# A change to a kernel

A Trainium2 kernel in raw Bass. Each change is traced through the code before it is run; then its result is given, and at the end why.

## The inputs

From the reference program:

~~~python
kernel_name = 'mk_xattn_ffn_d1_seqx_r4_ae64a7'
~~~

The reference program's inputs, by name, type and shape:

~~~text
x: float32 [4, 512, 512]
ctx_1024: float32 [4, 512, 256]
L0_xattn_in_proj_w: float32 [512, 256]
L0_xattn_conv_w: float32 [512, 1, 4]
L0_xattn_conv_b: float32 [512]
L0_xattn_x_proj_w: float32 [48, 512]
L0_xattn_dt_proj_w: float32 [512, 16]
L0_xattn_dt_proj_b: float32 [512]
L0_xattn_A_log: float32 [512, 16]
L0_xattn_D: float32 [512]
L0_ffn_factors: float32 [8, 512, 512]
L0_ffn_bias: float32 [512]
~~~

## The kernel

This version passes the check below. Parts that the changes do not touch are left out, as marked.

~~~python
from contextlib import ExitStack
import concourse.bass as bass
from concourse import mybir
ALU = mybir.AluOpType
ACT = mybir.ActivationFunctionType
F32 = mybir.dt.float32
BF16 = mybir.dt.bfloat16
P = 128
BATCH, L, DM = 4, 512, 256
DI, N, TAPS, RANK = 512, 16, 4, 16
KB = DI // P
CB = DM // P
FR = 8
PAIRS = N // 2
STEPS = BATCH * KB
EPS = 1e-5
H_RING = 8
BC_ROW = 32
BIAS_ROWS = (0, 64, 96)
WARM_UP = 32
SCALE_SLOTS = (4, 5, 6, 7)
MEAN, VAR, NORM, TURN, EVAC, LAYER, FINAL = range(7)
RAW_STATS = {8: ((12, 4), (12, 6), (12, 7)), 9: ((13, 3), (13, 4), (13, 5)),
             10: ((13, 6), (13, 7), (14, 2)), 11: ((14, 3), (14, 4), (14, 5))}
RAW_LAYER = {8: (13, 4), 9: (14, -1), 10: (14, 4), 11: (15, -1)}
RAW_FINAL = {8: (13, 7), 9: (14, 3), 10: (14, 7), 11: (15, 3)}
RAW_BIAS = {8: (13, 3), 9: (14, 1), 10: (14, 4), 11: (15, 2)}
W_ORDER = ((2, 0), (2, 1), (2, 2), (3, 3), (2, 3), (3, 0), (3, 1), (3, 2))
W_STEP = (10, 10, 11, 11, 12, 13, 14, 15)
POLY_BELOW = 2.0 ** -7
RESET = 1e28
SLOWEST = -1e-25
POOL_C = (0, 2, 4)
SUM_ORDER = (1, 0, 3, 2, 5, 4, 6, 7)
C_LAG = 3
SQ_SCALE = 3.0 ** -0.5
def build(nc, x, ctxT, w_inT, channel, x_projT, dt_wT, factors, bias, out):
    bc_dram = nc.dram_tensor("bc_scratch", (BATCH, 2 * N, L), F32, kind="Internal").ap()
    with ExitStack() as ctx:
        def sb(name, shape, dt=F32):
            return ctx.enter_context(nc.sbuf_tensor(name, shape, dt))
        def ps(name, shape):
            return ctx.enter_context(nc.psum_tensor(name, shape, F32))
        def sem(name):
            return ctx.enter_context(nc.semaphore(name))
        ident = sb("ident", [P, P])
# ... lines 47 to 49 left out
        w_in = sb("w_in", [P, CB, DI])
# ... lines 51 to 55 left out
        w_x = sb("w_x", [P, KB, 2 * N + BC_ROW])
# ... lines 57 to 59 left out
        ctx_sb = sb("ctx_sb", [P, CB, L])
        x1 = sb("x1", [P, BATCH * KB * DI])
        b_rep = sb("b_rep", [P, PAIRS, 2, L])
        c_rep = sb("c_rep", [P, PAIRS, 2, L])
        dt_low = sb("dt_low", [BC_ROW + 2 * N, L])
        bc = dt_low
# ... lines 66 to 71 left out
        l_dt = sb("l_dt", [P, L])
        q_dt = sb("q_dt", [P, L])
        dt = sb("dt", [P, 2, L])
        dtu = sb("dtu", [P, 2, L])
# ... lines 76 to 81 left out
        bias_row = xn
# ... lines 83 to 87 left out
        eps_col, sq_col, below_col, above_col = (cols[:, i:i + 1] for i in range(4))
        dA = ps("dA", [P, 2, 2, L])
        y = ps("y", [P, L])
        work0 = ps("work0", [P, L])
        work1 = ps("work1", [P, L])
        work2 = ps("work2", [P, L])
        w_x_landed, w_dt_landed, bias_landed, ch_landed = (
            sem(f"{n}_landed") for n in ("w_x", "w_dt", "bias", "ch"))
        w_in_landed = [sem(f"w_in_landed{c}") for c in range(CB)]
        first_ctx_landed = [sem(f"first_ctx_landed{c}") for c in range(CB)]
        ctx_landed = sem("ctx_landed")
        x_landed = sem("x_landed")
        ident_zero = sem("ident_zero")
        ident_ready = sem("ident_ready")
# ... lines 102 to 113 left out
        conv = sem("conv")
        u_done = sem("u_done")
        mulb_first = sem("mulb_first")
# ... lines 117 to 119 left out
        bc_evac = sem("bc_evac")
        dtl_evac = sem("dtl_evac")
        bc_stored = sem("bc_stored")
        b_landed = [sem(f"b_landed{j}") for j in range(PAIRS)]
        c_landed = [sem(f"c_landed{j}") for j in range(PAIRS)]
        d_mm, d_relu, d_abs, d_exp, d_sq, d_far, d_ln, d_poly, d_log, d_dt, d_dtu = (
            sem(f"d_{n}") for n in ("mm", "relu", "abs", "exp", "sq", "far", "ln", "poly", "log", "dt", "dtu"))
        y_init = sem("y_init")
        exp_done = sem("exp_done")
        mulb = sem("mulb")
# ... lines 130 to 152 left out
        def x1_block(b, k):
            return x1[:, bass.ds(b * (KB * DI) + k * DI, DI)]
        first_banks = [work0, work1, work2, y]
        z_bank = [work2[:], work1[:], dA[:, 0, 0, :], dA[:, 0, 1, :]]
        conv_order = [(n, i) for m in (0, 2) for i in range(1, TAPS) for n in (m, m + 1)]
        conv_order += [(n, i) for n in range(KB, STEPS) for i in range(1, TAPS)]
        def conv_count(n, i=TAPS - 1):
            return conv_order.index((n, i)) + 1
        def blocks_at(part, s, at):
            early = {t: ((t + KB, 4), (t + KB, 6), (t + KB, 7), (t + KB + 1, 0), (t + KB + 1, 4),
                         (t + KB + 2, -1), (t + KB + 2, 2)) for t in range(2 * KB)}
            if part <= NORM:
                early.update(RAW_STATS)
            return [t for t, parts in early.items() if parts[part] == (s, at)]
        def turned_by(s):
            return sum(at <= s for at in W_STEP)
        def w_at(s):
            return [w for w, at in zip(W_ORDER, W_STEP) if at == s]
        def rows_T(b, k):
            return x1_block(0, k) if b == 2 else acc[:, k, :]
        def on_pool(p):
            return p % PAIRS in POOL_C
        def pool_products(p):
            return sum(on_pool(q) for q in range(p + 1))
        def dve_products(p):
            return p + 1 - pool_products(p)
        def wait_product(eng, p):
            if on_pool(p):
                eng.wait_ge(pmulc, pool_products(p))
            else:
                eng.wait_ge(mulc, dve_products(p))
        def sums_to_free(p):
            return p // PAIRS * PAIRS + SUM_ORDER.index(p % PAIRS) + 1
        def dt_bank(n):
            return y if n == 0 else work2
        def x1_columns(b, k):
            return x1[:, bass.ds(b * (KB * DI), KB * DI)].rearrange("p (t d) -> p t d", t=KB)[:, :, k * P:(k + 1) * P]
        block = ctx.enter_context(nc.Block())
        @block.sync
        def _(sp):
            for c in range(CB):
                sp.dma_start(ctx_sb[:, c, :], ctxT[c * P:(c + 1) * P, 0, :]).then_inc(first_ctx_landed[c], 16)
                sp.dma_start(w_in[:, c, :], w_inT[c * P:(c + 1) * P, :]).then_inc(w_in_landed[c], 16)
            sp.dma_start(chan[:], channel.rearrange("(k p) t -> p k t", p=P)).then_inc(ch_landed, 16)
            sp.wait_ge(pads_ready, 1)
            for row in BIAS_ROWS:
                sp.dma_start(bias_row[row:row + 1, :], bias).then_inc(bias_landed, 16)
            sp.dma_start(w_x[:], x_projT.rearrange("(k p) e -> p k e", p=P)).then_inc(w_x_landed, 16)
            sp.dma_start(w_dt[0:RANK + 1, :], dt_wT).then_inc(w_dt_landed, 16)
            def load_x(b):
                if b > 0:
                    sp.wait_ge(x_landed, b * 16)
                sp.dma_start(x1[:, b * KB * DI:(b + 1) * KB * DI].rearrange("p (t d) -> p t d", t=KB),
                             x[b].rearrange("(t p) d -> p t d", p=P)).then_inc(x_landed, 16)
            load_x(0)
            sp.wait_ge(in_mm, KB)
            sp.dma_start(ctx_sb[:], ctxT[:, 1, :].rearrange("(c p) l -> p c l", p=P)).then_inc(ctx_landed, 16)
            load_x(1)
            def spread_bc(b):
                sp.wait_ge(bc_evac, b + 1)
                sp.dma_start(bc_dram[bass.ds(b, 1)].rearrange("b n l -> (b n) l"),
                             bc[BC_ROW:BC_ROW + 2 * N, :]).then_inc(bc_stored, 16)
                sp.wait_ge(bc_stored, (b + 1) * 16)
                rows = bc_dram[bass.ds(b, 1)].rearrange("b n l -> b (n l)")
                for j in range(PAIRS + 1):
                    if j < PAIRS:
                        if b > 0:
                            sp.wait_ge(mulb, b * (KB * PAIRS) - PAIRS + j + 1)
                        sp.dma_start(b_rep[:, j].rearrange("p i l -> p (i l)"),
                                     rows[:, 2 * j * L:(2 * j + 2) * L].to_broadcast([P, 2 * L])
                                     ).then_inc(b_landed[j], 16)
                    if j > 0:
                        if b > 0:
                            wait_product(sp, b * (KB * PAIRS) - PAIRS + j - 1)
                        sp.dma_start(c_rep[:, j - 1].rearrange("p i l -> p (i l)"),
                                     rows[:, (N + 2 * j - 2) * L:(N + 2 * j) * L].to_broadcast([P, 2 * L])
                                     ).then_inc(c_landed[j - 1], 16)
            def store(b, k):
                if b < BATCH - 2:
                    sp.wait_ge(t_final, b * KB + k + 1)
                elif b < BATCH - 1:
                    sp.wait_ge(r_final, k + 1)
                else:
                    sp.wait_ge(z_final, k + 1)
                sp.dma_start(out[bass.ds(b, 1), k * P:(k + 1) * P, :].rearrange("b p d -> (b p) d"),
                             x1_block(b, k)).then_inc(first_stored if b == 0 else out_stored, 16)
# ... lines 239 to 261 left out
            for k in range(KB):
                store(BATCH - 1, k)
            sp.wait_ge(first_stored, KB * 16)
            sp.wait_ge(out_stored, (STEPS - KB) * 16)
        @block.tensor
        def _(pe):
            def in_proj(bank, k, first=False):
                for c in range(CB):
                    if first:
                        pe.wait_ge(first_ctx_landed[c], 16)
                        pe.wait_ge(w_in_landed[c], 16)
                    mm = pe.matmul(bank[:], w_in[:, c, k * P:(k + 1) * P], ctx_sb[:, c, :],
                                   start=(c == 0), stop=(c == CB - 1))
                mm.then_inc(in_mm, 1)
            def x_proj(b):
                for k in range(KB):
                    if b == 0:
                        pe.wait_ge(u_done, k + 1)
                    mm = pe.matmul(work2[0:2 * N + BC_ROW, :], w_x[:, k, :], u[:, b % 2, k, :], start=(k == 0),
                                   stop=(k == KB - 1))
                mm.then_inc(x_mm, 1)
            def dt_proj(n):
                if n >= 2:
                    pe.wait_ge(d_dt, n)
                pe.matmul(dt_bank(n)[:], w_dt[0:BC_ROW, n % KB * P:(n % KB + 1) * P], dt_low[0:BC_ROW, :], start=True, stop=True
                          ).then_inc(d_mm, 1)
            def turn_y(s):
                pe.wait_ge(gated, s + 1)
                for t in range(KB):
                    tr = pe.transpose(work0[:, t * P:(t + 1) * P], yg[:, t * P:(t + 1) * P], ident[:])
                tr.then_inc(y_turned, 1)
            def turn_xn(t):
                pe.wait_ge(t_xn, t + 1)
                if t > 0:
                    pe.wait_ge(t_final, t)
                for k in range(KB):
                    tr = pe.transpose(work1[:, k * P:(k + 1) * P], xn[:, k * P:(k + 1) * P], ident[:])
                tr.then_inc(t_turned, 1)
# ... lines 300 to 307 left out
            def raw_layer(t):
                pe.wait_ge(w_evac, W_ORDER.index((2, KB - 1)) + 1)
                if t == 2 * KB:
                    pe.wait_ge(t_final, 2 * KB)
                else:
                    pe.wait_ge(r_final, t - 2 * KB)
                for k in range(KB):
                    mm = pe.matmul(work1[:], rows_T(2, k)[:, t % KB * P:(t % KB + 1) * P], fsum[:, k, :],
                                   start=(k == 0), stop=(k == KB - 1))
                mm.then_inc(r_mm, 1)
# ... lines 318 to 324 left out
            def factor_mean():
                pe.wait_ge(f_landed, FR * 16)
                pe.wait_ge(mean_w_ready, 1)
                for k in range(KB):
                    mm = pe.matmul(work1[:], mean_w[:], fsum[:, k, :], start=(k == 0), stop=(k == KB - 1))
                mm.then_inc(f_mean, 1)
            def last_layer(t):
                pe.wait_ge(t_xnT, t + 1)
                for k in range(KB):
                    pe.matmul(work1[:], xnT[:, k, :], fsum[:, k, :], start=(k == 0), stop=False)
                pe.matmul(work1[:], ones[:], bias_parts[:], start=False, stop=False)
                pe.matmul(work1[:], ident[:], x1_block(t // KB, t % KB), start=False, stop=True).then_inc(t_ffn, 1)
            def state_sum(s, j):
                wait_product(pe, s * PAIRS + j)
                for i in range(2):
                    mm = pe.matmul(y[:], ident[:], h[:, (s * PAIRS + j) % H_RING, i, :], start=False,
                                   stop=(j == SUM_ORDER[-1] and i == 1))
                mm.then_inc(summed, 1)
            def step(s):
                b, k = divmod(s, KB)
                nu = s + KB + 2
                new_batch = k == KB - 2 and b + 1 < BATCH
                for t in blocks_at(LAYER, s, -1):
                    last_layer(t)
                for t in [t for t in RAW_LAYER if RAW_LAYER[t] == (s, -1)]:
                    raw_layer(t)
                if s == KB:
                    factor_mean()
                if s > 0:
                    if turned_by(s - 1) > 0:
                        pe.wait_ge(w_evac, turned_by(s - 1))
                    pe.wait_ge(conv, conv_count(min(s + KB + 1, STEPS - 1)))
                    turn_y(s - 1)
                else:
                    pe.wait_ge(d_dt, 1)
                pe.matmul(y[:], diag_d[:, k, :], u[:, b % 2, k, :], start=True, stop=False).then_inc(y_init, 1)
                for i, j in enumerate(SUM_ORDER):
                    state_sum(s, j)
                    for t in blocks_at(TURN, s, i):
                        turn_xn(t)
                    if i in (1, 4):
                        for w in w_at(s)[i // 4:i // 4 + 1]:
                            turn_w(s, w)
                    if i == 1 and nu < STEPS:
                        pe.wait_ge(ctx_landed, nu // KB * 16)
                        if s > 0:
                            pe.wait_ge(x1_added, s)
                        else:
                            pe.wait_ge(conv, conv_count(KB))
                        in_proj(work0, nu % KB)
                    if i == 2 and not new_batch and s + 2 < STEPS:
                        dt_proj(s + 2)
                    if i == 2 and new_batch:
                        pe.wait_ge(d_dt, s + 2)
                        pe.wait_ge(u_done, s + KB + 2)
                        x_proj(b + 1)
                    for t in [t for t in RAW_LAYER if RAW_LAYER[t] == (s, i)]:
                        raw_layer(t)
                    if s == STEPS - 1 and i == 2:
                        pe.wait_ge(d_dt, STEPS)
                        z_layer(0, (0, 1))
                    if s == STEPS - 1 and i == 4:
                        pe.wait_ge(r_final, KB)
                        z_layer(1, (0, 1))
                    if s == STEPS - 1 and i == 6:
                        z_layer(0, (2,))
                        z_layer(1, (2,))
                    if i == 5 and new_batch:
                        pe.wait_ge(bc_evac, b + 2)
                        pe.wait_ge(dtl_evac, b + 2)
                        dt_proj(s + 2)
            pe.wait_ge(ones_ready, 1)
            for _ in range(WARM_UP):
                pe.matmul(y[:, 0:P], ones[:], ones[:], start=True, stop=True)
            for k in range(KB):
                in_proj(first_banks[k], k, first=(k == 0))
            pe.wait_ge(w_x_landed, 16)
            pe.wait_ge(pads_ready, 1)
            pe.wait_ge(conv, conv_count(2))
            x_proj(0)
            pe.wait_ge(w_dt_landed, 16)
            pe.wait_ge(conv, conv_count(KB - 1))
            pe.wait_ge(dtl_evac, 1)
            dt_proj(0)
            pe.wait_ge(ctx_landed, 16)
            in_proj(work0, 0)
            in_proj(work1, 1)
            pe.wait_ge(bc_evac, 1)
            dt_proj(1)
            pe.wait_ge(ident_ready, 1)
            pe.wait_ge(diag_ready, KB)
            for s in range(STEPS):
                if s == KB + 2:
# ... lines 418 to 420 left out
            z_layer(2, (0,))
            pe.wait_ge(w_evac, len(W_ORDER))
            turn_y(STEPS - 1)
            for t in range(KB):
# ... lines 425 to 431 left out
        def _(act):
            def conv_tap(bank, n):
                act.wait_ge(in_mm, n + 1)
                if n >= KB:
                    act.wait_ge(u_done, n - KB + 1)
                act.activation(acc[:, n % KB, :], bank[:], ACT.Identity, bias=cb[:, n % KB:n % KB + 1],
                               scale=cw[:, n % KB, TAPS - 1:TAPS]).then_inc(tap, 1)
            def first_silu(k):
                act.wait_ge(conv, conv_count(k))
                act.activation(u[:, 0, k, :], acc[:, k, :], ACT.Silu).then_inc(u_done, 1)
            def silu_batch(b):
                act.wait_ge(conv, conv_count(b * KB + KB - 1))
                if b >= 2:
                    act.wait_ge(y_init, (b - 1) * KB)
                    act.wait_ge(d_dtu, (b - 1) * KB)
                act.activation(u[:, b % 2], acc[:], ACT.Silu).then_inc(u_done, KB)
# ... lines 448 to 454 left out
            def minus_mean(mv, b, k, scratch, done):
                act.activation(scratch, x1_block(b, k), ACT.Copy, scale=-1.0 / DI, accum_out=mv[:, k, 0:1]
                               ).then_inc(done, 1)
            def var_sum(mv, b, k, scratch, after, n, done):
                act.wait_ge(after, n)
                act.activation(scratch, x1_block(b, k), ACT.Square, bias=mv[:, k, 0:1], accum_out=mv[:, k, 1:2]
                               ).then_inc(done, 1)
            def lnv(r, mv, ks, after, n, done, scale=1.0):
                act.wait_ge(after, n)
                act.activation(r[:, 0, ks], mv[:, ks, 1], ACT.Ln, bias=eps_col, scale=scale).then_inc(done, 1)
            def nb(r, mv, k, after, n, done):
                act.wait_ge(after, n)
                act.activation(r[:, 2, k:k + 1], mv[:, k, 0:1], ACT.Identity, scale=r[:, 1, k:k + 1]
                               ).then_inc(done, 1)
            def expv(r, ks, after, n, done):
                act.wait_ge(after, n)
                act.activation(r[:, 1, ks], r[:, 0, ks], ACT.Exp, scale=-0.5).then_inc(done, 1)
            def norm(dst, b, k, r, done):
                act.activation(dst, x1_block(b, k), ACT.Identity, bias=r[:, 2, k:k + 1],
                               scale=r[:, 1, k:k + 1]).then_inc(done, 1)
            def x_evac(b):
                act.wait_ge(x_mm, b + 1)
                if b > 0:
                    act.wait_ge(bc_stored, b * 16)
                    act.wait_ge(d_mm, b * KB)
                act.activation(bc[BC_ROW:BC_ROW + 2 * N, :], work2[BC_ROW:BC_ROW + 2 * N, :], ACT.Copy
                               ).then_inc(bc_evac, 1)
                if b > 0:
                    act.activation(dt_low[0:RANK, :], work2[0:RANK, :], ACT.Copy).then_inc(dtl_evac, 1)
            def softplus_signs(n):
                act.wait_ge(d_mm, n + 1)
                if n > 0:
                    act.wait_ge(d_dt, n)
                if n >= 2:
                    act.wait_ge(exp_done, (n - 1) * (2 * PAIRS))
                    act.wait_ge(dt_reset, n - 1)
                act.activation(dt[:, n % 2, :], dt_bank(n)[:], ACT.Relu).then_inc(d_relu, 1)
                act.wait_ge(d_relu, n + 1)
                act.activation(dt_bank(n)[:], dt_bank(n)[:], ACT.Abs).then_inc(d_abs, 1)
            def softplus_parts(n):
                act.wait_ge(d_abs, n + 1)
                act.activation(dt_bank(n)[:], dt_bank(n)[:], ACT.Exp, scale=-1.0).then_inc(d_exp, 1)
                act.wait_ge(d_exp, n + 1)
                act.activation(q_dt[:], dt_bank(n)[:], ACT.Square, scale=SQ_SCALE, bias=sq_col).then_inc(d_sq, 1)
                act.activation(l_dt[:], dt_bank(n)[:], ACT.Abs, bias=below_col).then_inc(d_far, 1)
                act.wait_ge(d_far, n + 1)
                act.activation(l_dt[:], l_dt[:], ACT.Ln, bias=above_col).then_inc(d_ln, 1)
            def w_copy(w):
                act.wait_ge(w_turned, W_ORDER.index(w) + 1)
                if w[0] == 2:
                    act.wait_ge(first_stored, KB * 16)
                else:
                    act.wait_ge(u_done, STEPS)
                act.activation(rows_T(*w), work0[:], ACT.Copy).then_inc(w_evac, 1)
            def t_xn_(t):
                act.wait_ge(t_nb, t + 1)
                norm(xn[:], t // KB, t % KB, t_r, t_xn)
            def t_xnT_(t):
                act.wait_ge(t_turned, t + 1)
                if t > 0:
                    act.wait_ge(t_ffn, t)
                act.activation(xnT[:].rearrange("p k l -> p (k l)"), work1[:], ACT.Copy).then_inc(t_xnT, 1)
            def t_final_(t):
                act.wait_ge(t_ffn, t + 1)
                act.activation(x1_block(t // KB, t % KB), work1[:], ACT.Copy).then_inc(t_final, 1)
            def decay(s, k, j, i):
                act.activation(dA[:, j % 2, i, :], dt[:, k % 2, :], ACT.Exp,
                               scale=a_neg[:, k, 2 * j + i:2 * j + i + 1]).then_inc(exp_done, 1)
            def decays(s, k, j):
                p = s * PAIRS + j
                if p >= 2 and on_pool(p - 2):
                    act.wait_ge(scanned, p - 1)
                elif p >= 2:
                    act.wait_ge(mulc, dve_products(p - 2))
                decay(s, k, j, 0)
                decay(s, k, j, 1)
            def step(s):
# ... lines 532 to 534 left out
                for j in range(PAIRS):
                    decays(s, k, j)
                    if s == KB + 1 and j in SCALE_SLOTS:
                        i = SCALE_SLOTS.index(j)
                        act.wait_ge(f_centred, i + 1)
                        act.activation(fsum[:, i, :], fsum[:, i, :], ACT.Copy, scale=FR ** -0.5).then_inc(f_scaled, 1)
                    if j == 0 and is_d:
                        softplus_signs(s + 1)
                    if j == 1 and is_d:
                        softplus_parts(s + 1)
                    if s == KB and j == 3:
                        act.wait_ge(f_mean, 1)
                        act.activation(row_b[:], work1[:], ACT.Copy).then_inc(f_mean_evac, 1)
                    for t in blocks_at(FINAL, s, j):
                        t_final_(t)
                    if j == 2 and is_g:
                        act.wait_ge(x_landed, (b + 2) * 16)
                        act.wait_ge(g_nb, b + 1)
                        minus_mean(g_mv, b + 1, k, g_scratch, g_mean)
# ... lines 554 to 601 left out
            for k in range(KB):
                first_silu(k)
            act.preload_act_table_set("natural_log_exp_and_others")
            act.activation(a_neg[:], a_log, ACT.Exp).then_inc(a_exp, 1)
            x_evac(0)
            softplus_signs(0)
            softplus_parts(0)
            conv_tap(work0, KB)
            conv_tap(work1, KB + 1)
            lnv(g_r, g_mv, slice(0, KB), g_aggr, KB, g_lnv)
            expv(g_r, slice(0, KB), g_lnv, 1, g_expv)
            act.wait_ge(a_ready, 1)
# ... lines 614 to 620 left out
        def _(dve):
            def conv_part(bank, n, i):
                if i == 1:
                    dve.wait_ge(tap, n + 1)
                else:
                    dve.wait_ge(conv, conv_count(n, i - 1))
                k = n % KB
                dve.scalar_tensor_tensor(out=acc[:, k, i:L], in0=bank[:, 0:L - i],
                                         scalar=cw[:, k, TAPS - 1 - i:TAPS - i], in1=acc[:, k, i:L],
                                         op0=ALU.mult, op1=ALU.add).then_inc(conv, 1)
            def split_bias(i, part):
                rows = slice(BIAS_ROWS[i], P)
                if part == 0:
                    if i == 0:
                        dve.wait_ge(bias_landed, 16 * len(BIAS_ROWS))
                    else:
                        dve.wait_ge(bias_rest, i)
                    dve.tensor_copy(bias_parts[rows, :], bias_row[rows, :]).then_inc(bias_split, 1)
                else:
                    dve.wait_ge(bias_split, i)
                    dve.tensor_tensor(bias_row[rows, :], bias_row[rows, :], bias_parts[rows, :], ALU.subtract
                                      ).then_inc(bias_rest, 1)
            def stats(stat, b, k, done):
                dve.bn_stats(stat[:, k, :], x1_block(b, k)).then_inc(done, 1)
            def aggr(mv, stat, k, after, n, done):
                dve.wait_ge(after, n)
                dve.bn_aggr(mv[:, k, :], stat[:, k, :]).then_inc(done, 1)
            def shift(r, mv, ks, after, n, done, sign=-1.0):
                dve.wait_ge(after, n)
                dve.scalar_tensor_tensor(out=r[:, 2, ks], in0=mv[:, ks, 0], scalar=sign, in1=r[:, 1, ks],
                                         op0=ALU.mult, op1=ALU.mult).then_inc(done, 1)
            def softplus_poly(n):
                dve.wait_ge(d_sq, n + 1)
                dve.wait_ge(d_far, n + 1)
                dve.scalar_tensor_tensor(out=dt_bank(n)[:], in0=q_dt[:], scalar=13.0 / 16.0, in1=dt_bank(n)[:],
                                         op0=ALU.add, op1=ALU.mult).then_inc(d_poly, 1)
            def softplus_sum(n):
                dve.wait_ge(d_ln, n + 1)
                dve.wait_ge(d_poly, n + 1)
                dve.tensor_tensor(dt_bank(n)[:], dt_bank(n)[:], l_dt[:], ALU.min).then_inc(d_log, 1)
                dve.wait_ge(d_log, n + 1)
                dve.tensor_tensor(dt[:, n % 2, :], dt_bank(n)[:], dt[:, n % 2, :], ALU.add).then_inc(d_dt, 1)
            def raw_final(t):
                dve.wait_ge(r_mm, t - 2 * KB + 1)
                dve.wait_ge(r_bias, t - 2 * KB + 1)
                dve.wait_ge(t_expv, t + 1)
                dve.scalar_tensor_tensor(out=x1_block(2, t % KB), in0=work1[:], scalar=t_r[:, 1, t % KB:t % KB + 1],
                                         in1=x1_block(2, t % KB), op0=ALU.mult, op1=ALU.add).then_inc(r_final, 1)
            def scan(s, j):
                dve.wait_ge(exp_done, (s * PAIRS + j) * 2 + 2)
                if s * PAIRS + j == 0:
                    dve.wait_ge(mulb_first, 1)
                else:
                    dve.wait_ge(mulb, s * PAIRS + j + 1)
                pair = h[:, (s * PAIRS + j) % H_RING].rearrange("p i l -> p (i l)")
                decay = dA[:, j % 2].rearrange("p i l -> p (i l)")
                dve.tensor_tensor_scan(pair if j in POOL_C else decay, decay, pair, 0.0, ALU.mult, ALU.add
                                       ).then_inc(scanned, 1)
            def times_c(b, s, j):
                dve.wait_ge(scanned, s * PAIRS + j + 1)
                dve.wait_ge(c_landed[j], (b + 1) * 16)
                dve.tensor_tensor(h[:, (s * PAIRS + j) % H_RING], dA[:, j % 2], c_rep[:, j], ALU.mult
                                  ).then_inc(mulc, 1)
            def gate_y(s):
                dve.wait_ge(summed, (s + 1) * PAIRS)
                dve.wait_ge(g_done, s + 1)
                if s > 0:
                    dve.wait_ge(y_turned, s)
                dve.tensor_tensor(yg[:], y[:], gate[:, s % KB, :], ALU.mult).then_inc(gated, 1)
            def add_x1(s):
                b, k = divmod(s, KB)
                dve.wait_ge(y_turned, s + 1)
                dve.wait_ge(g_done, (b + 1) * KB)
                dve.tensor_tensor(x1_columns(b, k), work0[:].rearrange("p (t d) -> p t d", t=KB),
                                  x1_columns(b, k), ALU.add).then_inc(x1_added, 1)
            def step(s):
                b, k = divmod(s, KB)
                nv = s + KB + 2
                is_c, is_d = nv < STEPS, s + 1 < STEPS
                for j in range(PAIRS):
                    scan(s, j)
                    if j == 0 and s > 0 and nv - 1 < STEPS:
                        conv_part(work0, nv - 1, 3)
                    if j == 1 and s > 0:
                        gate_y(s - 1)
                    if j == 3 and s > 0:
                        add_x1(s - 1)
                    if j == 2 and is_d:
                        softplus_poly(s + 1)
                        softplus_sum(s + 1)
                    if j == 5 and k == KB - 1 and b + 1 < BATCH:
                        shift(g_r, g_mv, slice(0, KB), g_expv, b + 2, g_nb, 1.0)
                    for t in [t for t in RAW_FINAL if RAW_FINAL[t] == (s, j)]:
                        raw_final(t)
                    if j == 6 and is_c:
                        conv_part(work0, nv, 1)
                    if j == 7 and is_c:
                        conv_part(work0, nv, 2)
                    if j not in POOL_C:
                        times_c(b, s, j)
            dve.memset(ones[:], 1.0).then_inc(ones_ready, 1)
            dve.memset(mean_w[:], 1.0 / DI).then_inc(mean_w_ready, 1)
            dve.memset(eps_col, EPS)
            dve.memset(sq_col, -0.75 * SQ_SCALE)
            dve.memset(below_col, -POLY_BELOW)
            dve.memset(above_col, 1.0 + POLY_BELOW)
            dve.memset(w_dt[:], 0.0)
            dve.memset(bias_row[:], 0.0)
            dve.memset(dt_low[:], 1.0).then_inc(pads_ready, 1)
            for i in range(2 * len(BIAS_ROWS) - 1):
                split_bias((i + 1) // 2, i % 2)
            for m in (0, 2):
                for i in range(1, TAPS):
                    for n in (m, m + 1):
                        conv_part(first_banks[n], n, i)
            dve.wait_ge(ident_ready, 1)
            dve.wait_ge(ch_landed, 16)
            for k in range(KB):
                dve.tensor_scalar(diag_d[:, k, :], ident[:], dsk[:, k:k + 1], None, ALU.mult).then_inc(diag_ready, 1)
            dve.wait_ge(x_mm, 1)
            dve.tensor_copy(dt_low[0:RANK, :], work2[0:RANK, :]).then_inc(dtl_evac, 1)
            dve.wait_ge(a_exp, 1)
            dve.tensor_scalar(a_neg[:], a_neg[:], -1.0, SLOWEST, ALU.mult, ALU.min).then_inc(a_ready, 1)
            dve.wait_ge(x_landed, 16)
            for k in range(KB):
                stats(g_stat, 0, k, g_bn)
            for k in range(KB):
                aggr(g_mv, g_stat, k, g_bn, k + 1, g_aggr)
            softplus_poly(0)
            softplus_sum(0)
            for i in range(1, TAPS):
                conv_part(work0, KB, i)
            dve.wait_ge(d_dt, 1)
            dve.wait_ge(u_done, 1)
            dve.tensor_tensor(dtu[:, 0, :], dt[:, 0, :], u[:, 0, 0, :], ALU.mult).then_inc(d_dtu, 1)
            dve.wait_ge(d_dtu, 1)
            dve.memset(dt[:, 0, 0:1], RESET).then_inc(dt_reset, 1)
            for i in range(1, TAPS):
                conv_part(work1, KB + 1, i)
            shift(g_r, g_mv, slice(0, KB), g_expv, 1, g_nb)
            dve.wait_ge(b_landed[0], 16)
            dve.tensor_tensor(h[:, 0], b_rep[:, 0], dtu[:, 0, :].unsqueeze(1).to_broadcast([P, 2, L]), ALU.mult
                              ).then_inc(mulb_first, 1)
            for s in range(STEPS):
                step(s)
            gate_y(STEPS - 1)
# ... lines 767 to 779 left out
        def _(pool):
            def dt_times_u(n, k):
                pool.wait_ge(d_dt, n + 1)
                pool.wait_ge(u_done, n + 1)
                pool.tensor_tensor(dtu[:, k % 2, :], dt[:, k % 2, :], u[:, n // KB % 2, k, :], ALU.mult).then_inc(d_dtu, 1)
                pool.wait_ge(d_dtu, n + 1)
                pool.memset(dt[:, k % 2, 0:1], RESET).then_inc(dt_reset, 1)
            def times_c(p):
                pool.wait_ge(scanned, p + 1)
                pool.wait_ge(c_landed[p % PAIRS], (p // (KB * PAIRS) + 1) * 16)
                pool.tensor_tensor(h[:, p % H_RING], h[:, p % H_RING], c_rep[:, p % PAIRS], ALU.mult
                                   ).then_inc(pmulc, 1)
# ... lines 792 to 798 left out
            def load_factor(r):
                src = factors[r].rearrange("(k p) e -> p k e", p=P)
                if r == 0:
                    pool.dma_start(fsum[:], src).then_inc(f_landed, 16)
                else:
                    pool.wait_ge(f_landed, r * 16)
                    pool.dma_start(fsum[:], src, accum_op=ALU.add).then_inc(f_landed, 16)
            def centre(k):
                pool.wait_ge(f_mean_evac, 1)
                pool.tensor_tensor(fsum[:, k, :], fsum[:, k, :], row_b[:], ALU.subtract).then_inc(f_centred, 1)
            def late_column(half):
                cols = slice(half * (L // 2), (half + 1) * (L // 2))
                pool.wait_ge(gated, STEPS)
                pool.wait_ge(w_evac, W_ORDER.index((3, KB - 1)) + 1)
                pool.tensor_tensor(acc[:, KB - 1, cols], acc[:, KB - 1, cols], yg[:, cols], ALU.add
                                   ).then_inc(z_late, 1)
            def raw_bias(t):
                pool.wait_ge(t_var, t + 1)
                pool.wait_ge(w_turned, W_ORDER.index((2, KB - 1)) + 1)
                pool.wait_ge(row_landed, 16)
                pool.tensor_tensor(x1_block(2, t % KB), x1_block(2, t % KB), row_b[:], ALU.add).then_inc(r_bias, 1)
            def with_bias(t):
                pool.wait_ge(x1_added, STEPS)
                pool.wait_ge(row_landed, 16)
                pool.tensor_tensor(h[:, t, 0, :], x1_block(BATCH - 1, t), row_b[:], ALU.add).then_inc(z_bias, 1)
            def step(s):
                b, k = divmod(s, KB)
                for j in range(PAIRS):
                    p = s * PAIRS + j
                    if j % 4 == 1 and s > 0 and 3 + 2 * (s - 1) + j // 4 < FR:
                        load_factor(3 + 2 * (s - 1) + j // 4)
                    if s == KB + 1 and j % 2 == 1:
                        centre(j // 2)
                    for t in [t for t in RAW_BIAS if RAW_BIAS[t] == (s, j)]:
                        raw_bias(t)
                    if p > 0:
                        times_b(b, s, k, j)
                    if p >= C_LAG and on_pool(p - C_LAG):
                        times_c(p - C_LAG)
                if s + 1 < STEPS:
                    dt_times_u(s + 1, (k + 1) % KB)
            pool.memset(ident[:], 0.0).then_inc(ident_zero, 1)
            pool.wait_ge(ident_zero, 1)
            pool.affine_select(out=ident[:], in_=ident[:], compare_op=ALU.not_equal, fill=1.0, base=0,
                               pattern=[[-1, P]], channel_multiplier=1).then_inc(ident_ready, 1)
            pool.wait_ge(x_landed, 16)
            for r in range(3):
                load_factor(r)
            for s in range(STEPS):
                pool.wait_ge(d_dtu, s + 1)
                step(s)
# ... lines 850 to 857 left out
def kernel(**inputs):
# ... lines 859 to 879 left out
    args = [nc.dram_tensor(n, v.shape, mybir.dt.from_np(v.dtype), kind="ExternalInput").ap()
            for n, v in arrays.items()]
    out = nc.dram_tensor("out", (BATCH, L, DI), F32, kind="ExternalOutput").ap()
# ... lines 883 to 886 left out
~~~

## The check

Each version is built for the chip and then run in the instruction-level simulator with its race detector on. The run must end, and the outputs must be finite and agree with the reference within bounds. A version can fail by a data race, a semaphore race, a deadlock, NaN or inf, wrong values, a read of memory that it has not written, or a refusal by the build. The simulator fills memory that was never written with NaN and refuses most reads of bytes that still belong to an earlier tile.

## Change 1, to the kernel above

~~~diff
--- before.py
+++ after.py
@@ -93,7 +93,9 @@
         work2 = ps("work2", [P, L])
         w_x_landed, w_dt_landed, bias_landed, ch_landed = (
             sem(f"{n}_landed") for n in ("w_x", "w_dt", "bias", "ch"))
-        w_in_landed = [sem(f"w_in_landed{c}") for c in range(CB)]
+        w_in_first = sem("w_in_first")
+        w_in_rest = sem("w_in_rest")
+        b_first = sem("b_first")
         first_ctx_landed = [sem(f"first_ctx_landed{c}") for c in range(CB)]
         ctx_landed = sem("ctx_landed")
         x_landed = sem("x_landed")
@@ -156,6 +158,9 @@
         z_bank = [work2[:], work1[:], dA[:, 0, 0, :], dA[:, 0, 1, :]]
         conv_order = [(n, i) for m in (0, 2) for i in range(1, TAPS) for n in (m, m + 1)]
         conv_order += [(n, i) for n in range(KB, STEPS) for i in range(1, TAPS)]
+        first_bc = dA[0:BC_ROW + 2 * N, 0, 0, :]
+        first_spread = [("b", 1), ("c", 1), ("b", 2), ("c", 0), ("b", 3), ("c", 3), ("b", 4), ("c", 2), ("b", 5),
+                        ("c", 5), ("b", 6), ("c", 4), ("b", 7), ("c", 6), ("c", 7), ("b", 0)]
         def conv_count(n, i=TAPS - 1):
             return conv_order.index((n, i)) + 1
         def blocks_at(part, s, at):
@@ -185,18 +190,20 @@
             return p // PAIRS * PAIRS + SUM_ORDER.index(p % PAIRS) + 1
         def dt_bank(n):
             return y if n == 0 else work2
+        def e_bank(n):
+            return dA[:, 0, 0, :] if n == 0 else work2[:]
         def x1_columns(b, k):
             return x1[:, bass.ds(b * (KB * DI), KB * DI)].rearrange("p (t d) -> p t d", t=KB)[:, :, k * P:(k + 1) * P]
         block = ctx.enter_context(nc.Block())
         @block.sync
         def _(sp):
-            for c in range(CB):
-                sp.dma_start(ctx_sb[:, c, :], ctxT[c * P:(c + 1) * P, 0, :]).then_inc(first_ctx_landed[c], 16)
-                sp.dma_start(w_in[:, c, :], w_inT[c * P:(c + 1) * P, :]).then_inc(w_in_landed[c], 16)
+            w_columns = w_inT.rearrange("(c p) e -> p c e", p=P)
+            sp.dma_start(ctx_sb[:, 0, :], ctxT[0:P, 0, :]).then_inc(first_ctx_landed[0], 16)
+            sp.dma_start(w_in[:, :, 0:P], w_columns[:, :, 0:P]).then_inc(w_in_first, 16)
+            sp.dma_start(ctx_sb[:, 1, :], ctxT[P:2 * P, 0, :]).then_inc(first_ctx_landed[1], 16)
             sp.dma_start(chan[:], channel.rearrange("(k p) t -> p k t", p=P)).then_inc(ch_landed, 16)
+            sp.dma_start(w_in[:, :, P:DI], w_columns[:, :, P:DI]).then_inc(w_in_rest, 16)
             sp.wait_ge(pads_ready, 1)
-            for row in BIAS_ROWS:
-                sp.dma_start(bias_row[row:row + 1, :], bias).then_inc(bias_landed, 16)
             sp.dma_start(w_x[:], x_projT.rearrange("(k p) e -> p k e", p=P)).then_inc(w_x_landed, 16)
             sp.dma_start(w_dt[0:RANK + 1, :], dt_wT).then_inc(w_dt_landed, 16)
             def load_x(b):
@@ -205,6 +212,8 @@
                 sp.dma_start(x1[:, b * KB * DI:(b + 1) * KB * DI].rearrange("p (t d) -> p t d", t=KB),
                              x[b].rearrange("(t p) d -> p t d", p=P)).then_inc(x_landed, 16)
             load_x(0)
+            for row in BIAS_ROWS:
+                sp.dma_start(bias_row[row:row + 1, :], bias).then_inc(bias_landed, 16)
             sp.wait_ge(in_mm, KB)
             sp.dma_start(ctx_sb[:], ctxT[:, 1, :].rearrange("(c p) l -> p c l", p=P)).then_inc(ctx_landed, 16)
             load_x(1)
@@ -214,19 +223,28 @@
                              bc[BC_ROW:BC_ROW + 2 * N, :]).then_inc(bc_stored, 16)
                 sp.wait_ge(bc_stored, (b + 1) * 16)
                 rows = bc_dram[bass.ds(b, 1)].rearrange("b n l -> b (n l)")
+                def spread_b(j):
+                    sp.dma_start(b_rep[:, j].rearrange("p i l -> p (i l)"),
+                                 rows[:, 2 * j * L:(2 * j + 2) * L].to_broadcast([P, 2 * L])
+                                 ).then_inc(b_landed[j], 16)
+                def spread_c(j):
+                    sp.dma_start(c_rep[:, j].rearrange("p i l -> p (i l)"),
+                                 rows[:, (N + 2 * j) * L:(N + 2 * j + 2) * L].to_broadcast([P, 2 * L])
+                                 ).then_inc(c_landed[j], 16)
+                if b == 0:
+                    for kind, j in first_spread:
+                        if kind == "b":
+                            spread_b(j)
+                        else:
+                            spread_c(j)
+                    return
                 for j in range(PAIRS + 1):
                     if j < PAIRS:
-                        if b > 0:
-                            sp.wait_ge(mulb, b * (KB * PAIRS) - PAIRS + j + 1)
-                        sp.dma_start(b_rep[:, j].rearrange("p i l -> p (i l)"),
-                                     rows[:, 2 * j * L:(2 * j + 2) * L].to_broadcast([P, 2 * L])
-                                     ).then_inc(b_landed[j], 16)
+                        sp.wait_ge(mulb, b * (KB * PAIRS) - PAIRS + j + 1)
+                        spread_b(j)
                     if j > 0:
-                        if b > 0:
-                            wait_product(sp, b * (KB * PAIRS) - PAIRS + j - 1)
-                        sp.dma_start(c_rep[:, j - 1].rearrange("p i l -> p (i l)"),
-                                     rows[:, (N + 2 * j - 2) * L:(N + 2 * j) * L].to_broadcast([P, 2 * L])
-                                     ).then_inc(c_landed[j - 1], 16)
+                        wait_product(sp, b * (KB * PAIRS) - PAIRS + j - 1)
+                        spread_c(j - 1)
             def store(b, k):
                 if b < BATCH - 2:
                     sp.wait_ge(t_final, b * KB + k + 1)
@@ -269,7 +287,7 @@
                 for c in range(CB):
                     if first:
                         pe.wait_ge(first_ctx_landed[c], 16)
-                        pe.wait_ge(w_in_landed[c], 16)
+                        pe.wait_ge(w_in_first, 16)
                     mm = pe.matmul(bank[:], w_in[:, c, k * P:(k + 1) * P], ctx_sb[:, c, :],
                                    start=(c == 0), stop=(c == CB - 1))
                 mm.then_inc(in_mm, 1)
@@ -277,7 +295,7 @@
                 for k in range(KB):
                     if b == 0:
                         pe.wait_ge(u_done, k + 1)
-                    mm = pe.matmul(work2[0:2 * N + BC_ROW, :], w_x[:, k, :], u[:, b % 2, k, :], start=(k == 0),
+                    mm = pe.matmul(first_bc if b == 0 else work2[0:2 * N + BC_ROW, :], w_x[:, k, :], u[:, b % 2, k, :], start=(k == 0),
                                    stop=(k == KB - 1))
                 mm.then_inc(x_mm, 1)
             def dt_proj(n):
@@ -348,8 +366,6 @@
                     last_layer(t)
                 for t in [t for t in RAW_LAYER if RAW_LAYER[t] == (s, -1)]:
                     raw_layer(t)
-                if s == KB:
-                    factor_mean()
                 if s > 0:
                     if turned_by(s - 1) > 0:
                         pe.wait_ge(w_evac, turned_by(s - 1))
@@ -372,6 +388,8 @@
                         else:
                             pe.wait_ge(conv, conv_count(KB))
                         in_proj(work0, nu % KB)
+                    if s == KB and i == 2:
+                        factor_mean()
                     if i == 2 and not new_batch and s + 2 < STEPS:
                         dt_proj(s + 2)
                     if i == 2 and new_batch:
@@ -397,10 +415,11 @@
             for _ in range(WARM_UP):
                 pe.matmul(y[:, 0:P], ones[:], ones[:], start=True, stop=True)
             for k in range(KB):
+                if k == 1:
+                    pe.wait_ge(w_in_rest, 16)
                 in_proj(first_banks[k], k, first=(k == 0))
             pe.wait_ge(w_x_landed, 16)
             pe.wait_ge(pads_ready, 1)
-            pe.wait_ge(conv, conv_count(2))
             x_proj(0)
             pe.wait_ge(w_dt_landed, 16)
             pe.wait_ge(conv, conv_count(KB - 1))
@@ -408,10 +427,15 @@
             dt_proj(0)
             pe.wait_ge(ctx_landed, 16)
             in_proj(work0, 0)
+            pe.wait_ge(ident_ready, 1)
+            pe.wait_ge(bc_evac, 1)
+            for i in range(2):
+                row = BC_ROW + i
+                mm = pe.matmul(dA[:, 1, i, :], ident[0:BC_ROW + 2 * N, row:row + 1].to_broadcast([BC_ROW + 2 * N, P]),
+                               bc[:], start=True, stop=True)
+            mm.then_inc(b_first, 1)
             in_proj(work1, 1)
-            pe.wait_ge(bc_evac, 1)
             dt_proj(1)
-            pe.wait_ge(ident_ready, 1)
             pe.wait_ge(diag_ready, KB)
             for s in range(STEPS):
                 if s == KB + 2:
@@ -477,7 +501,8 @@
                 if b > 0:
                     act.wait_ge(bc_stored, b * 16)
                     act.wait_ge(d_mm, b * KB)
-                act.activation(bc[BC_ROW:BC_ROW + 2 * N, :], work2[BC_ROW:BC_ROW + 2 * N, :], ACT.Copy
+                source = first_bc if b == 0 else work2
+                act.activation(bc[BC_ROW:BC_ROW + 2 * N, :], source[BC_ROW:BC_ROW + 2 * N, :], ACT.Copy
                                ).then_inc(bc_evac, 1)
                 if b > 0:
                     act.activation(dt_low[0:RANK, :], work2[0:RANK, :], ACT.Copy).then_inc(dtl_evac, 1)
@@ -489,14 +514,19 @@
                     act.wait_ge(exp_done, (n - 1) * (2 * PAIRS))
                     act.wait_ge(dt_reset, n - 1)
                 act.activation(dt[:, n % 2, :], dt_bank(n)[:], ACT.Relu).then_inc(d_relu, 1)
-                act.wait_ge(d_relu, n + 1)
+                act.wait_ge(d_relu, n)
                 act.activation(dt_bank(n)[:], dt_bank(n)[:], ACT.Abs).then_inc(d_abs, 1)
+            def first_abs():
+                act.wait_ge(d_mm, 1)
+                act.activation(q_dt[:], y[:], ACT.Abs).then_inc(d_abs, 1)
+                act.wait_ge(bc_evac, 1)
+                act.wait_ge(dtl_evac, 1)
             def softplus_parts(n):
                 act.wait_ge(d_abs, n + 1)
-                act.activation(dt_bank(n)[:], dt_bank(n)[:], ACT.Exp, scale=-1.0).then_inc(d_exp, 1)
+                act.activation(e_bank(n), q_dt[:] if n == 0 else e_bank(n), ACT.Exp, scale=-1.0).then_inc(d_exp, 1)
                 act.wait_ge(d_exp, n + 1)
-                act.activation(q_dt[:], dt_bank(n)[:], ACT.Square, scale=SQ_SCALE, bias=sq_col).then_inc(d_sq, 1)
-                act.activation(l_dt[:], dt_bank(n)[:], ACT.Abs, bias=below_col).then_inc(d_far, 1)
+                act.activation(q_dt[:], e_bank(n), ACT.Square, scale=SQ_SCALE, bias=sq_col).then_inc(d_sq, 1)
+                act.activation(l_dt[:], e_bank(n), ACT.Abs, bias=below_col).then_inc(d_far, 1)
                 act.wait_ge(d_far, n + 1)
                 act.activation(l_dt[:], l_dt[:], ACT.Ln, bias=above_col).then_inc(d_ln, 1)
             def w_copy(w):
@@ -522,6 +552,8 @@
                                scale=a_neg[:, k, 2 * j + i:2 * j + i + 1]).then_inc(exp_done, 1)
             def decays(s, k, j):
                 p = s * PAIRS + j
+                if p == 1:
+                    act.wait_ge(mulb_first, 1)
                 if p >= 2 and on_pool(p - 2):
                     act.wait_ge(scanned, p - 1)
                 elif p >= 2:
@@ -542,7 +574,9 @@
                         softplus_signs(s + 1)
                     if j == 1 and is_d:
                         softplus_parts(s + 1)
-                    if s == KB and j == 3:
+                    if s == 0 and j == 1:
+                        conv_tap(work1, KB + 1)
+                    if s == KB and j == 5:
                         act.wait_ge(f_mean, 1)
                         act.activation(row_b[:], work1[:], ACT.Copy).then_inc(f_mean_evac, 1)
                     for t in blocks_at(FINAL, s, j):
@@ -602,12 +636,11 @@
             for k in range(KB):
                 first_silu(k)
             act.preload_act_table_set("natural_log_exp_and_others")
+            x_evac(0)
             act.activation(a_neg[:], a_log, ACT.Exp).then_inc(a_exp, 1)
-            x_evac(0)
-            softplus_signs(0)
+            first_abs()
             softplus_parts(0)
             conv_tap(work0, KB)
-            conv_tap(work1, KB + 1)
             lnv(g_r, g_mv, slice(0, KB), g_aggr, KB, g_lnv)
             expv(g_r, slice(0, KB), g_lnv, 1, g_expv)
             act.wait_ge(a_ready, 1)
@@ -652,13 +685,17 @@
             def softplus_poly(n):
                 dve.wait_ge(d_sq, n + 1)
                 dve.wait_ge(d_far, n + 1)
-                dve.scalar_tensor_tensor(out=dt_bank(n)[:], in0=q_dt[:], scalar=13.0 / 16.0, in1=dt_bank(n)[:],
+                dve.scalar_tensor_tensor(out=e_bank(n), in0=q_dt[:], scalar=13.0 / 16.0, in1=e_bank(n),
                                          op0=ALU.add, op1=ALU.mult).then_inc(d_poly, 1)
             def softplus_sum(n):
                 dve.wait_ge(d_ln, n + 1)
                 dve.wait_ge(d_poly, n + 1)
-                dve.tensor_tensor(dt_bank(n)[:], dt_bank(n)[:], l_dt[:], ALU.min).then_inc(d_log, 1)
+                dve.tensor_tensor(l_dt[:] if n == 0 else e_bank(n), e_bank(n), l_dt[:], ALU.min).then_inc(d_log, 1)
                 dve.wait_ge(d_log, n + 1)
+                if n == 0:
+                    dve.scalar_tensor_tensor(out=dt[:, 0, :], in0=y[:], scalar=0.0, in1=l_dt[:], op0=ALU.max,
+                                             op1=ALU.add).then_inc(d_dt, 1)
+                    return
                 dve.tensor_tensor(dt[:, n % 2, :], dt_bank(n)[:], dt[:, n % 2, :], ALU.add).then_inc(d_dt, 1)
             def raw_final(t):
                 dve.wait_ge(r_mm, t - 2 * KB + 1)
@@ -699,6 +736,12 @@
                 is_c, is_d = nv < STEPS, s + 1 < STEPS
                 for j in range(PAIRS):
                     scan(s, j)
+                    if s == 0 and j in (0, 1):
+                        conv_part(work0, KB, j + 1)
+                    if s == 0 and j == 1:
+                        conv_part(work0, KB, 3)
+                    if s == 0 and j in (3, 4, 5):
+                        conv_part(work1, KB + 1, j - 2)
                     if j == 0 and s > 0 and nv - 1 < STEPS:
                         conv_part(work0, nv - 1, 3)
                     if j == 1 and s > 0:
@@ -727,8 +770,6 @@
             dve.memset(w_dt[:], 0.0)
             dve.memset(bias_row[:], 0.0)
             dve.memset(dt_low[:], 1.0).then_inc(pads_ready, 1)
-            for i in range(2 * len(BIAS_ROWS) - 1):
-                split_bias((i + 1) // 2, i % 2)
             for m in (0, 2):
                 for i in range(1, TAPS):
                     for n in (m, m + 1):
@@ -738,7 +779,7 @@
             for k in range(KB):
                 dve.tensor_scalar(diag_d[:, k, :], ident[:], dsk[:, k:k + 1], None, ALU.mult).then_inc(diag_ready, 1)
             dve.wait_ge(x_mm, 1)
-            dve.tensor_copy(dt_low[0:RANK, :], work2[0:RANK, :]).then_inc(dtl_evac, 1)
+            dve.tensor_copy(dt_low[0:RANK, :], first_bc[0:RANK, :]).then_inc(dtl_evac, 1)
             dve.wait_ge(a_exp, 1)
             dve.tensor_scalar(a_neg[:], a_neg[:], -1.0, SLOWEST, ALU.mult, ALU.min).then_inc(a_ready, 1)
             dve.wait_ge(x_landed, 16)
@@ -748,19 +789,17 @@
                 aggr(g_mv, g_stat, k, g_bn, k + 1, g_aggr)
             softplus_poly(0)
             softplus_sum(0)
-            for i in range(1, TAPS):
-                conv_part(work0, KB, i)
             dve.wait_ge(d_dt, 1)
             dve.wait_ge(u_done, 1)
             dve.tensor_tensor(dtu[:, 0, :], dt[:, 0, :], u[:, 0, 0, :], ALU.mult).then_inc(d_dtu, 1)
             dve.wait_ge(d_dtu, 1)
             dve.memset(dt[:, 0, 0:1], RESET).then_inc(dt_reset, 1)
-            for i in range(1, TAPS):
-                conv_part(work1, KB + 1, i)
+            dve.wait_ge(b_first, 1)
+            dve.tensor_tensor(h[:, 0], dA[:, 1], dtu[:, 0, :].unsqueeze(1).to_broadcast([P, 2, L]), ALU.mult
+                              ).then_inc(mulb_first, 1)
             shift(g_r, g_mv, slice(0, KB), g_expv, 1, g_nb)
-            dve.wait_ge(b_landed[0], 16)
-            dve.tensor_tensor(h[:, 0], b_rep[:, 0], dtu[:, 0, :].unsqueeze(1).to_broadcast([P, 2, L]), ALU.mult
-                              ).then_inc(mulb_first, 1)
+            for i in range(2 * len(BIAS_ROWS) - 1):
+                split_bias((i + 1) // 2, i % 2)
             for s in range(STEPS):
                 step(s)
             gate_y(STEPS - 1)
@@ -825,8 +864,8 @@
                 b, k = divmod(s, KB)
                 for j in range(PAIRS):
                     p = s * PAIRS + j
-                    if j % 4 == 1 and s > 0 and 3 + 2 * (s - 1) + j // 4 < FR:
-                        load_factor(3 + 2 * (s - 1) + j // 4)
+                    if j % 4 == 1 and s + j // 4 > 0 and 2 * s + j // 4 < FR:
+                        load_factor(2 * s + j // 4)
                     if s == KB + 1 and j % 2 == 1:
                         centre(j // 2)
                     for t in [t for t in RAW_BIAS if RAW_BIAS[t] == (s, j)]:
@@ -841,9 +880,8 @@
             pool.wait_ge(ident_zero, 1)
             pool.affine_select(out=ident[:], in_=ident[:], compare_op=ALU.not_equal, fill=1.0, base=0,
                                pattern=[[-1, P]], channel_multiplier=1).then_inc(ident_ready, 1)
-            pool.wait_ge(x_landed, 16)
-            for r in range(3):
-                load_factor(r)
+            pool.wait_ge(x_landed, 2 * 16)
+            load_factor(0)
             for s in range(STEPS):
                 pool.wait_ge(d_dtu, s + 1)
                 step(s)
~~~

### Trace

**Step 1. Hunks in order.**
- Semaphores: `w_in_landed[c]` gives way to `w_in_first`, `w_in_rest`, and `b_first` is new.
- `first_bc` is `dA[0:64, 0, 0, :]`; `first_spread` orders 16 DMAs; `e_bank(0)` is `dA[:, 0, 0, :]`, otherwise `work2`.
- SP: `w_in` is loaded by columns 0:128 and 128:512, the bias rows move after `load_x(0)`, and batch 0 is spread in a new order.
- PE: `x_proj(0)` goes to `first_bc` without its `conv` wait; two matmuls fill `dA[:, 1, 0:2]`; `factor_mean` moves to s=4, i=2.
- ACT: `x_evac(0)` precedes the `a_neg` Exp; `first_abs` replaces `softplus_signs(0)`; `wait_ge(d_relu, n)`; p=1 waits for `mulb_first`; the `work1` tap moves to s=0, j=1; the mean evacuation moves to j=5.
- DVE: the n=0 softplus is rewritten, convs 4 and 5 move into step 0, h[:,0] reads `dA[:, 1]`, `split_bias` is later.
- Pool: factors follow a new schedule after `x_landed` 32.

**Step 2. Weights.** Does every `in_proj` read landed columns? k=0 reads columns 0:128 for both c, after `w_in_first` 16 and each `first_ctx_landed[c]`. `if k == 1: pe.wait_ge(w_in_rest, 16)` stands before k=1, 2, 3. No printed wait names `w_in_landed` any longer. Each new semaphore here has one DMA and is waited at its full 16.

**Step 3. x_proj(0) without `conv_count(2)`.** That wait protected `work2`, which held conv bank n=2. The output is now dA bank 0, which no earlier printed line uses. The operand waits are `u_done` k+1. Before `dt_proj(0)` writes `y`, `conv_count(3)` = 12 closes all the first banks, and that also covers `work2` for `dt_proj(1)` and `work0`/`work1` for the next projections.

**Step 4. Evacuating `first_bc`.** DVE copies partitions 0:16 while ACT copies 32:64 of the same bank. The Trainium skill's PSUM page counts collisions by bank and 32-partition quadrant; these are quadrants 0 and 1, so they do not collide. Both wait for `x_mm` 1. `first_bc` is an AP sliced again by partition, an ordinary view.

**Step 5. Softplus for n=0.** `first_abs` waits `d_mm` 1 and reads `y` into `q_dt`, raising `d_abs` to 1, then waits `bc_evac` 1 and `dtl_evac` 1. Exp may then overwrite dA bank 0: both readers of `first_bc` have finished. Square overwrites `q_dt` only after `d_exp` 1. DVE waits `d_sq` 1 and `d_far` 1 before writing `e_bank(0)`, so ACT has left that bank. `l_dt` = min(e_bank, l_dt) waits `d_ln` and `d_poly`, and `d_log` 1 orders the next read. The last operation gives max(y, 0) + l_dt, the same value as relu plus log. It has one PSUM input and one SBUF input, which is legal. PE rewrites `y` only after `d_dt` 1.

**Step 6. `wait_ge(d_relu, n)`.** Is it one too low? The printed Relu is now called only for n≥1. After Relu(1) the count is 1, the waited value; after Relu(15) it is 15. The wait still covers its own Relu, so Abs does not start in place too early.

**Step 7. The broadcast matmul.** K is 64 partitions of `ident`, column 32 or 33 repeated 128 times by step 0; rhs is `bc[:]`, [64, 512]; output is [128, 512], one bank each. The value is bc row 32 or 33 on every partition, which is B for n=0, 1. Is every row of `bc` written? Rows 0:16 are (`dtl_evac` 1, waited before `dt_proj(0)`), rows 16:32 hold 1.0 from the memset, rows 32:64 follow `bc_evac` 1. No NaN meets a zero weight. `ident_ready` is waited above. Each matmul uses start=True in its own bank; one increment on the second is enough, since the TensorE page says matmuls complete in program order.

**Step 8. Who touches dA[:, 1] next?** DVE waits `b_first` 1 and multiplies by `dtu` after `d_dtu` 1, then raises `mulb_first`. ACT's first writer there is the decay of p=1, behind `if p == 1: act.wait_ge(mulb_first, 1)`. For p=0, the decay overwrites dA[:, 0] and reads `dt[:, 0]`; its wait before step 0 lies in left-out lines, but any order that makes `dt[:, 0]` ready also follows `d_log`, the last DVE read of e_bank(0). `x_evac(1)` rewrites `dt_low` after `d_mm` 4, which is behind these matmuls on PE.

**Step 9. Step 0 order and deadlock.** `conv_order` after 12 wants (4,1..3), (5,1..3), (6,1..). DVE issues (4,1) at j=0, (4,2), (4,3) at j=1, (5,1..3) at j=3, 4, 5, (6,1), (6,2) at j=6, 7: the same order. Tap 5 is before the loop; tap 6 comes in ACT j=1, needing in_mm 6, which PE reaches before step 0. PE at i=1 waits `conv_count(4)` = 15, raised at DVE j=1, and then overwrites `work0`. At s=1 it waits `conv_count(6)` = 21, so `work1` is free too. `mulb_first` needs only `d_dt`, `b_first` and DVE work before the steps, so ACT's p=1 wait closes no circle.

**Step 10. Spread.** `first_spread` names b 0..7 and c 0..7 once each. The slice `(N + 2j)` equals the old one shifted by one. b0 is last; its first reader is now p=8 in `times_b`, whose b_landed wait is left out. If that wait were gated by k==0, s=1 would be unprotected; the printed lines do not decide it. Batches 1 to 3 keep their `mulb` and product waits.

**Step 11. Factors and the mean.** r = 2s + j//4: s=0 gives 1; s=1 gives 2, 3; s=2 gives 4, 5; s=3 gives 6, 7. All eight load once, each behind `f_landed` r·16. `x_landed` 32 comes from `load_x(1)`, which needs only in_mm 4. At s=4, i=2 PE has used products j=1, 0, 3; ACT's wait at j=5 comes after decays 0..5, so PE can get there. `turn_xn(0)` at s=5 reuses `work1` after `t_xn` 1, whose ACT issue belongs after (4,7), behind the evacuation at j=5. `centre` at s=5 waits `f_mean_evac`.

**Step 12. Bias split.** Three DMAs, wait 48, with the same partition starts 0, 64, 96 and the same alternating waits. `xn` is rewritten by t=0's norm from s=4, and ACT has by then waited on many `mulc` counts from DVE after the split. Whether `g_scratch` shares `xn` is left out; `g_nb` now rises before the split.

**Step 13. Weighing.** No printed line yields a fault. The riskiest new access is the p=1 decay over `dA[:, 1]`, closed by `act.wait_ge(mulb_first, 1)`; the reuse of bank 0 is closed by the `bc_evac` and `dtl_evac` waits in `first_abs`. What remains is a race through the unseen `times_b` wait. The forecast is a pass.

Verdict before the run: it passes the check (chance of passing: 80 in 100).

### Result

The version passed the check. It also gave the right result on a Trainium2 chip.

## Why change 1 passed

A near version failed with a data race:

~~~text
PsumBankConflict: PSUM bank conflict (core 0): Activation READ(y) and the earlier DVE READ(y) both use PSUM bank 4, partitions 0-31, and nothing orders them: the earlier instruction is DVE instruction #27 and engine Activation is only synchronized with DVE instructions through #26.
Prior Instruction I-2224 : DVE TensorScalarPtr wait:S[d_mm]>=1 out=[dt.float32@dt_set:[[1024, 128], [1, 512]]] in=[dt.float32@y_set:[[512, 128], [1, 512]], 0] op0=AluOpType.max reverse0=False op1=AluOpType.bypass reverse1=False apply_transpose=False is_tensor_scalar_addr=False is_scalar_tensor_tensor=False is_tensor_tensor_scan=False negate_second_output=False  update:S[d_relu]++1
[cut]
~~~

From that version to this one (the hunks that bear on the fault; 2 others are left out):

~~~diff
--- before.py
+++ after.py
@@ -513,17 +515,17 @@
                     act.wait_ge(dt_reset, n - 1)
                 act.activation(dt[:, n % 2, :], dt_bank(n)[:], ACT.Relu).then_inc(d_relu, 1)
-                act.wait_ge(d_relu, n + 1)
+                act.wait_ge(d_relu, n)
                 act.activation(dt_bank(n)[:], dt_bank(n)[:], ACT.Abs).then_inc(d_abs, 1)
             def first_abs():
                 act.wait_ge(d_mm, 1)
-                act.activation(q_dt[:], dt_bank(0)[:], ACT.Abs).then_inc(d_abs, 1)
-                act.wait_ge(d_relu, 1)
+                act.activation(q_dt[:], y[:], ACT.Abs).then_inc(d_abs, 1)
+                act.wait_ge(bc_evac, 1)
+                act.wait_ge(dtl_evac, 1)
             def softplus_parts(n):
                 act.wait_ge(d_abs, n + 1)
-                act.activation(dt_bank(n)[:], q_dt[:] if n == 0 else dt_bank(n)[:], ACT.Exp, scale=-1.0
-                               ).then_inc(d_exp, 1)
+                act.activation(e_bank(n), q_dt[:] if n == 0 else e_bank(n), ACT.Exp, scale=-1.0).then_inc(d_exp, 1)
                 act.wait_ge(d_exp, n + 1)
-                act.activation(q_dt[:], dt_bank(n)[:], ACT.Square, scale=SQ_SCALE, bias=sq_col).then_inc(d_sq, 1)
-                act.activation(l_dt[:], dt_bank(n)[:], ACT.Abs, bias=below_col).then_inc(d_far, 1)
+                act.activation(q_dt[:], e_bank(n), ACT.Square, scale=SQ_SCALE, bias=sq_col).then_inc(d_sq, 1)
+                act.activation(l_dt[:], e_bank(n), ACT.Abs, bias=below_col).then_inc(d_far, 1)
                 act.wait_ge(d_far, n + 1)
                 act.activation(l_dt[:], l_dt[:], ACT.Ln, bias=above_col).then_inc(d_ln, 1)
@@ -687,11 +686,15 @@
                 dve.wait_ge(d_sq, n + 1)
                 dve.wait_ge(d_far, n + 1)
-                dve.scalar_tensor_tensor(out=dt_bank(n)[:], in0=q_dt[:], scalar=13.0 / 16.0, in1=dt_bank(n)[:],
+                dve.scalar_tensor_tensor(out=e_bank(n), in0=q_dt[:], scalar=13.0 / 16.0, in1=e_bank(n),
                                          op0=ALU.add, op1=ALU.mult).then_inc(d_poly, 1)
             def softplus_sum(n):
                 dve.wait_ge(d_ln, n + 1)
                 dve.wait_ge(d_poly, n + 1)
-                dve.tensor_tensor(dt_bank(n)[:], dt_bank(n)[:], l_dt[:], ALU.min).then_inc(d_log, 1)
+                dve.tensor_tensor(l_dt[:] if n == 0 else e_bank(n), e_bank(n), l_dt[:], ALU.min).then_inc(d_log, 1)
                 dve.wait_ge(d_log, n + 1)
+                if n == 0:
+                    dve.scalar_tensor_tensor(out=dt[:, 0, :], in0=y[:], scalar=0.0, in1=l_dt[:], op0=ALU.max,
+                                             op1=ALU.add).then_inc(d_dt, 1)
+                    return
                 dve.tensor_tensor(dt[:, n % 2, :], dt_bank(n)[:], dt[:, n % 2, :], ALU.add).then_inc(d_dt, 1)
             def raw_final(t):
@@ -778,6 +781,4 @@
             dve.wait_ge(x_mm, 1)
             dve.tensor_copy(dt_low[0:RANK, :], first_bc[0:RANK, :]).then_inc(dtl_evac, 1)
-            dve.wait_ge(d_mm, 1)
-            dve.tensor_scalar(dt[:, 0, :], dt_bank(0)[:], 0.0, None, ALU.max).then_inc(d_relu, 1)
             dve.wait_ge(a_exp, 1)
             dve.tensor_scalar(a_neg[:], a_neg[:], -1.0, SLOWEST, ALU.mult, ALU.min).then_inc(a_ready, 1)
~~~

The easiest break is PSUM bank `y` during the first softplus, where ACT's Abs and a DVE operation both read it. The PSUM page of the Trainium skill counts read against read as a collision in one bank and quadrant, and the message applies the same rule.

In the near version, DVE ran `dve.tensor_scalar(dt[:, 0, :], dt_bank(0)[:], 0.0, None, ALU.max)` after `d_mm` 1. ACT ran its Abs of the same bank, also after `d_mm` 1. ACT's `act.wait_ge(d_relu, 1)` stood only after the Abs. The message prints the DVE max; the ACT reader is that Abs, because the ACT accesses to `y` that follow it in the softplus come after `act.wait_ge(d_relu, 1)`.

This version removes the early read. DVE first reads the result of `dt_proj(0)` in `y` in the `n == 0` operation with `op0=ALU.max`, behind `dve.wait_ge(d_ln, n + 1)` and `dve.wait_ge(d_log, n + 1)`. ACT raises `d_ln` only after Exp, which waits for `d_abs` 1, so the Abs is complete. The original kernel kept Relu and Abs both on ACT.

The exponent now lives in dA bank 0. There `act.wait_ge(bc_evac, 1)` and `act.wait_ge(dtl_evac, 1)` finish both readers of `first_bc` before Exp writes. DVE touches the exponent only after `d_sq` and `d_far`. The near version on a chip: not run.

The trace in hindsight. The forecast was right. Step 5 decided it: it traces `d_abs`, `d_exp`, `d_ln` and `d_log` and closes the reuse of dA bank 0. It never sets ACT's read of `y` against DVE's read, though its chain orders that pair too.

Step 11 is false in `load_x(1)`, "which needs only in_mm 4": it also waits `x_landed` 16.

The pass settles for the simulator, and the correct chip result supports, the doubts left on omitted lines: the `b_landed` wait in `times_b` (step 10), the wait before the p=0 decay (step 8), and whether `g_scratch` shares `xn` (step 12).

To carry over. When work on a PSUM bank is moved between ACT and DVE, check pairs of reads as well as writes: each needs a semaphore chain from the first engine's completed access to the second's, unless the quadrants differ.
